# A change to a kernel

A Trainium2 kernel in raw Bass. Each change is traced through the code before it is run; then its result is given, and at the end why.

## The inputs

The reference program's inputs, by name, type and shape:

~~~text
L0_attn_x: float32 [2, 2048, 128]
L0_attn_Wq: float32 [128, 128]
L0_attn_Wk: float32 [128, 128]
L0_attn_Wv: float32 [128, 128]
L0_attn_Wo: float32 [128, 128]
L0_attn_Wf: float32 [16, 128]
L0_attn_delta: float32 [16]
L0_attn_norm_weight: float32 [128]
L0_ffn_Wr: float32 [8, 128]
L0_ffn_W1: float32 [8, 512, 128]
L0_ffn_W2: float32 [8, 128, 512]
L0_ffn_W3: float32 [8, 512, 128]
~~~

## The kernel

This version passes the check below. Parts that the changes do not touch are left out, as marked.

~~~python
from contextlib import ExitStack
import numpy as np
import concourse.bass as bass
from concourse import mybir
F32 = mybir.dt.float32
F16 = mybir.dt.float16
BF16 = mybir.dt.bfloat16
I32 = mybir.dt.int32
ALU = mybir.AluOpType
ACT = mybir.ActivationFunctionType
AX_X = mybir.AxisListType.X
P = 128
BATCH, SEQ, D = 2, 2048, 128
TOK = BATCH * SEQ
NCH = TOK // P
CPB = NCH // BATCH
H, HD = 16, 8
SUB = 64
NS = P // SUB
E, FF = 8, 512
FB = FF // P
R = E - 1
GRP = 4
NGRP = NCH // GRP
NBLK = NCH + R - 1
ROW = D + 1
LN_EPS, RMS_EPS = 1e-5, 1e-6
WS = 64.0
QS = 2.0 * WS
OS = QS * QS * WS
BIG = -1.0e30
DROWS = 3 * H + 3 * NS + SUB
NLB, NSEL = 3 * H, 3 * NS
COLS = {}
# ... lines 35 to 40 left out
NCONST = _at
NKEPT = COLS["smask"][1]
# ... lines 43 to 47 left out
    def put(name, v):
        a, b = COLS[name]
        c[:, a:b] = v
# ... lines 51 to 76 left out
    def bits(a):
        return (np.ascontiguousarray(a).view(np.uint32) >> 16).astype(np.uint16)
    return bits(left), bits(right.reshape(DROWS, H * SUB))
def build(nc, x, wqkv, wo, wrf, delta, nw, w13, w2, const, dleft, dright, out,
          qk_scr, lb_scr, xsort, ytok):
    dleft, dright = dleft.bitcast(BF16), dright.bitcast(BF16)
    with ExitStack() as ctx:
        def sb(name, shape, dt=F32):
            return ctx.enter_context(nc.sbuf_tensor(name, shape, dt))
        def sem(name):
            return ctx.enter_context(nc.semaphore(name))
        def wait(eng, s, value):
            if isinstance(value, int) and value <= 0:
                return
            eng.wait_ge(s, value)
        def at(eng, value):
            return value if isinstance(value, int) else eng.snap(value)
        def loop(eng, count, body, peel=1, start=0):
            for i in range(start, start + peel):
                body(i)
            if start + peel < count:
                with eng.Fori(start + peel, count) as i:
                    body(i)
        class Region:
            def __init__(self, name, kib):
                self.tensor, self.at, self.size = sb(name, [P, kib * 256]), 0, kib * 256
            def take(self, shape, dt=F32):
                per = 1 if dt in (F32, I32) else 2
                n = int(np.prod(shape[1:]))
                words = -(-n // per)
                a = self.at
                self.at += words
                assert self.at <= self.size, (self.at, self.size)
                v = self.tensor[0:shape[0], a:a + words]
                if dt != F32:
                    v = v.bitcast(dt)
                names = "abcd"[:len(shape) - 1]
                if len(shape) > 2:
                    v = v.rearrange(f"p ({' '.join(names)}) -> p {' '.join(names)}",
                                    **{k: m for k, m in zip(names[1:], shape[2:])})
                return v
            def again(self, at=0):
                self.at = at
        PS = ctx.enter_context(nc.psum_tensor("PS", [P, 8, 512], F32))
        kept_cst = sb("kept_cst", [P, NKEPT])
        w2_first = sb("w2_first", [P, FB, D])
        x_sb = sb("x_sb", [P, NCH, D])
        rows = sb("rows", [P, NCH, ROW])
        attn = rows[:, :, 0:D]
# ... lines 126 to 129 left out
        sdec = sb("sdec", [P, NCH, H])
        dec = sb("dec", [P, NCH * NS])
        small = sb("small", [P, 12, NCH])
        mean_var = sb("mean_var", [P, 2, GRP, 2])
        stats = sb("stats", [P, 2, GRP, 6])
        g0, g1, ssq, sdv, rstd = (small[:, k, :] for k in range(5))
        rmax, rsum, ptop, den, den2, oscore, slot = (small[:, k, :] for k in range(5, 12))
        slot_i = sb("slot_i", [P, NCH], I32)
        expert = sb("expert", [1, NBLK], I32)
        ids = sb("ids", [P, NBLK], I32)
        eps = sb("eps", [P, 3])
        eps_ln, eps_rms, one = eps[:, 0:1], eps[:, 1:2], eps[:, 2:3]
        wrf_sb = sb("wrf_sb", [P, E + H])
        delta_sb = sb("delta_sb", [P, H])
        nw_sb = sb("nw_sb", [P, 1])
# ... lines 145 to 147 left out
        Z = Region("Z", 48)
# ... lines 149 to 172 left out
        def cc(name):
            a, b = COLS[name]
            return kept_cst[:, a:b] if b <= NKEPT else early_cst[:, a - NKEPT:b - NKEPT]
        C = Region("C", 44)
# ... lines 177 to 197 left out
        o_sb = C.take([P, 2, D])
        squares = C.take([P, 2, D])
# ... lines 200 to 204 left out
        C.again()
        silu = C.take([P, 2, FF])
        hid = C.take([P, 2, FF])
        ysb = C.take([P, 2, D])
        yt = C.take([P, NCH, D])
        C.again(late)
        xrow = C.take([P, 2, ROW])
        xsh = C.take([P, 2, P], F16)
# ... lines 213 to 216 left out
            def __missing__(self, name):
                self[name] = sem(name)
                return self[name]
        S = Sems()
        NCONSTDMA = 4
        lg = PS[:, 2:4, :].rearrange("p b (c n) -> p (b c) n", n=2 * 512 // NCH)
        rank_ps = PS[:, 4, 0:NCH * R].rearrange("p (c e) -> p c e", e=R)
        ntok_ps = PS[:, 4, NCH * R:2 * NCH * R].rearrange("p (c e) -> p e c", e=R)
        def chunk(i, b, k=0):
            return ((b - k) % 2) * CPB + i + (b - k) // 2
        LEAD = 4
        NQ = 8
        def share(q):
            return slice(q * NCH // NQ, (q + 1) * NCH // NQ)
        block = ctx.enter_context(nc.Block())
        @block.sync
        def _(sp):
            def load_x(i):
                for u in range(4):
                    gs = bass.ds(at(sp, (4 * i + u) * GRP), GRP)
                    wait(sp, S[f"x_in{u}"], 16 * i)
                    sp.dma_start(x_sb[:, gs, :], x.rearrange("(c p) d -> p c d", p=P)[:, gs, :]
                                 ).then_inc(S[f"x_in{u}"], 16)
            loop(sp, NGRP // 4, load_x)
            def load_w(i):
                for u in range(4):
                    e = at(sp, 4 * i + u)
                    wait(sp, S["w_lo"], 4 * i + u - 3)
                    sp.dma_start(wstage[:, u, :, :], w13[:, bass.ds(e, 1)].rearrange("p o w f -> p (o w) f")
                                 ).then_inc(S[f"stage_in{u}"], 16)
# ... lines 247 to 255 left out
            def store_parts(g):
                v = g % 4
                sp.wait_ge(S["qk_hi"], 2 * g + 2)
                sp.wait_ge(S["qk_lo"], 2 * g + 2)
                if g == 4:
                    sp.wait_ge(S["qk_out0"], 16)
                    load_stack(0, 0)
                    for b in range(2):
                        load_exponents(chunk(0, b), b)
                sp.dma_start(qk_scr[g * GRP:(g + 1) * GRP].rearrange("c k r i -> r (c k) i"),
                             parts[:, v].rearrange("p c k i -> p (c k) i")).then_inc(S[f"qk_out{v}"], 16)
            def load_stack(cs, b):
                of_chunk = qk_scr[bass.ds(cs, 1)].rearrange("o k r i -> (o k) r i")
                sp.dma_start(qk_st[b][0:2 * HD], of_chunk.rearrange("(t k) (d h) i -> (k d) t (h i)", k=2, h=H)
                             ).then_inc(S[f"st_in{b}"], 16)
                sp.dma_start(qk_st[b][2 * HD:3 * HD], of_chunk[0::3].rearrange("t (d h) i -> d t (h i)", h=H)
                             ).then_inc(S[f"st_in{b}"], 16)
            def load_exponents(cs, b):
                sp.dma_start(dR[NLB:NLB + NSEL, b, :],
                             lb_scr[:, bass.ds(cs, 1)].rearrange("p o s h i -> (p o) s (h i)")
                             ).then_inc(S[f"dr_in{b}"], 16)
            def store_exponents():
                sp.wait_ge(S["lb_parts"], 3)
                for k in range(4):
                    for p in range(3):
                        sp.dma_start(lb_scr[p, 8 * k:8 * k + 8].rearrange("c s h i -> h (c s) i"),
                                     lbS[32 * k:32 * k + H, p, :].rearrange("p (n i) -> p n i", i=SUB)
                                     ).then_inc(S["lb_moved"], 16)
            def load_exponent_rows():
                sp.wait_ge(S["lb_moved"], 16 * 12)
                for p in range(3):
                    sp.dma_start(dL[p * H:(p + 1) * H].rearrange("p c (s i) -> p (c s) i", i=SUB),
                                 lb_scr[p].rearrange("c s h i -> h (c s) i")).then_inc(S["dl_in"], 16)
            for g in range(NGRP):
                store_parts(g)
                if g == 0:
                    store_exponents()
                if g == 1:
                    load_exponent_rows()
            def load_step(i):
                for b in range(2):
                    n, c = 2 * i + b, chunk(i, b)
# ... lines 298 to 310 left out
                        sp.wait_ge(S["qk_f32"], 2 * NGRP)
                    wait(sp, S["pe_i"], used)
                    sp.dma_start(q_now[:, b, :], qT[:, tok]).then_inc(S[f"q_in{b}"], 16)
            loop(sp, CPB, load_step)
            for b in range(2):
                sp.wait_ge(S[f"scattered{b}"], 16 * CPB)
            sp.wait_ge(S["pe_a"], 2 * NCH - 2)
            def load_rows(i):
                for u in range(2):
                    n = 2 * i + u
                    tok = bass.ds(at(sp, n * P), P)
                    wait(sp, S["xs_ps"], n - 1)
                    wait(sp, S["id_copied"], n - 1)
                    sp.dma_start(xrow[:, u, :], xsort[tok, :]).then_inc(S[f"xrow_in{u}"], 16)
            load_rows(0)
            for b in range(2):
                sp.wait_ge(S[f"q_in{b}"], 16 * CPB)
            sp.dma_start(w2_sb[:, 1:E], w2[:, 1:E]).then_inc(S["w2_in"], 16)
            loop(sp, NBLK // 2, load_rows, peel=0, start=1)
            for u in range(2):
                sp.wait_ge(S[f"y_out{u}"], 16 * (NBLK // 2))
            token_rows = [t[0:TOK].rearrange("(c p) d -> p c d", p=P) for t in (ytok, out)]
            for q in range(NQ):
                sp.dma_start(yt[:, share(q)], token_rows[0][:, share(q)]).then_inc(S[f"yt_in{q}"], 16)
            for q in range(NQ):
                sp.wait_ge(S["dve_out"], (q + 1) * NCH // NQ)
                sp.dma_start(token_rows[1][:, share(q)], yt[:, share(q)]).then_inc(S["stored"], 16)
            sp.wait_ge(S["stored"], 16 * NQ)
        @block.gpsimd
        def _(pool):
            pool.memset(zero, 0.0).then_inc(S["pool_init"], 1)
# ... lines 342 to 347 left out
            def low(i):
                for u in range(2):
                    g = 2 * i + u
                    cols = bass.ds(g * GRP * P, GRP * P)
                    pool.wait_ge(S["xnT_sb"], g + 1)
                    pool.wait_ge(S["xh_ready"], g + 1)
                    pool.tensor_tensor(xl[:, cols], xnT[:, u, :], xh[:, cols], ALU.subtract).then_inc(S["xl_ready"], 1)
            loop(pool, NGRP // 2, low)
            pool.dma_start(xsort.rearrange("(p n) r -> p n r", n=NBLK), zero).then_inc(S["init_out"], 16)
            pool.wait_ge(S["lbT_sb"], 1)
            pool.wait_ge(S["tot_ps"], 1)
# ... lines 359 to 361 left out
            def low_parts():
                def group(i):
                    for v in range(4):
                        g = 4 * i + v
                        cols = bass.ds(g * GRP * P, GRP * P)
                        wait(pool, S[f"qk_out{v}"], 16 * i)
                        for t, src in ((0, qT[:, cols]), (1, kT[:, v, :])):
                            pool.wait_ge(S["qk_hi"], 2 * g + 1 + t)
                            pool.tensor_tensor(parts[:, v, :, 1 + t, :], src.rearrange("p (c i) -> p c i", i=P),
                                               parts[:, v, :, 3 * t, :], ALU.subtract).then_inc(S["qk_lo"], 1)
                loop(pool, NGRP // 4, group)
            pool.wait_ge(S["const_in"], 16 * NCONSTDMA)
            pool.wait_ge(S["init_out"], 16)
            pool.wait_ge(S["slots"], 1)
            low_parts()
            pool.wait_ge(S["decays"], 3)
# ... lines 378 to 382 left out
            def scatter(n):
                b, c = n % 2, chunk(n // 2, n % 2)
                wait(pool, S[f"scattered{b}"], 16 * (n // 2))
                pool.indirect_dma_start(xsort, bass.IndirectOffsetOnAxis(ap=slot_i[:, c:c + 1], axis=0),
                                        rows[:, c, :], None).then_inc(S[f"scattered{b}"], 16)
            for n in range(NCH):
                b, c = n % 2, chunk(n // 2, n % 2)
                wait(pool, S["pe_u"], n - 1)
                pool.tensor_tensor(kd[:, b, :].rearrange("p (d h) -> p d h", h=H),
                                   k2[:, c, :].rearrange("p (d h) -> p d h", h=H),
                                   sdec[:, c, :].unsqueeze(1).broadcast_to([P, HD, H]),
                                   ALU.mult).then_inc(S["pool_kd"], 1)
                wait(pool, S["pe_av"], n - 1)
                pool.tensor_tensor(v2[:, b, :].rearrange("p (h s e) -> p h s e", s=NS, e=HD),
                                   v_sb[:, c, :].rearrange("p (h e) -> p h e", e=HD).unsqueeze(2)
                                   .broadcast_to([P, H, NS, HD]),
                                   cc("smask").unsqueeze(1).unsqueeze(3).broadcast_to([P, H, NS, HD]),
                                   ALU.mult).then_inc(S["pool_v2"], 1)
                for k in range(n + LEAD if n else 0, min(n + LEAD + 1, NCH)):
                    scatter(k)
            for n in range(NBLK):
                pool.wait_ge(S["y_sb"], n + 1)
                pool.wait_ge(S["id_copied"], n + 1)
                pool.indirect_dma_start(ytok, bass.IndirectOffsetOnAxis(ap=ids[:, n:n + 1], axis=0),
                                        ysb[:, n % 2, :], None).then_inc(S[f"y_out{n % 2}"], 16)
                c = n - LEAD
                if c == 0:
                    pool.wait_ge(S["rms"], 1)
                if 0 <= c < NCH:
                    pool.tensor_scalar(attn[:, c, :], attn[:, c, :], rstd[:, c:c + 1], None, ALU.mult
                                       ).then_inc(S["pool_attn"], 1)
                    pool.wait_ge(S["pool_attn"], c + 1)
                    pool.tensor_tensor(x_sb[:, c, :], x_sb[:, c, :], attn[:, c, :], ALU.add).then_inc(S["x_done"], 1)
        @block.scalar
        def _(act):
            for dst, src in ((kept_cst[:], const[:, 0:NKEPT]), (wrf_sb[:], wrf), (early_cst, const[:, NKEPT:NCONST]),
                             (delta_sb[:], delta.partition_broadcast(P))):
                act.dma_start(dst, src).then_inc(S["const_in"], 16)
            act.wait_ge(S["eps_set"], 3)
            def deviation(g):
                gs = slice(g * GRP, (g + 1) * GRP)
                act.wait_ge(S["ln_aggr"], g + 1)
                act.activation(sdv[:, gs], mean_var[:, g % 2, :, 1], ACT.Sqrt, bias=eps_ln).then_inc(S["ln_sd"], 1)
            deviation(0)
            for g in range(NGRP):
# ... lines 428 to 432 left out
                wait(act, S["xl_ready"], g - 1)
                act.activation(xnT[:, u, :], PS[:, u, :], ACT.Copy).then_inc(S["xnT_sb"], 1)
                act.activation(xh[:, g * GRP * P:(g + 1) * GRP * P], PS[:, u, :], ACT.Copy).then_inc(S["xh_ready"], 1)
                act.wait_ge(S[f"stage_in{g % 4}"], 16 * (g // 4) + 16)
                act.activation(w13h[:, g, :, 0, :], wstage[:, g % 4, :, :], ACT.Copy, scale=WS).then_inc(S["w_hi"], 1)
            act.wait_ge(S["weights_in"], 16 * 4)
            act.activation(wqh[:], wraw.rearrange("p w d -> p (w d)"), ACT.Copy, scale=WS).then_inc(S["wq_hi"], 1)
            act.wait_ge(S["forget_abs"], 1)
            act.activation(ze, ze, ACT.Exp).then_inc(S["forget_exp"], 1)
# ... lines 442 to 455 left out
            def exponent_part(p):
                act.wait_ge(S["lb_rest"], p)
                act.activation(lbS[:, p, :], lbT, ACT.Copy).then_inc(S["lb_parts"], 1)
# ... lines 459 to 483 left out
            def attend(i):
                for b in range(2):
                    n = 2 * i + b
                    known = isinstance(n, int)
                    def has(k):
                        return not known or 0 <= n - k < NCH
                    def decays(half):
                        act.wait_ge(S["pe_d"], 2 * n + half + 1)
                        wait(act, S["dve_p"], 2 * n + half - 1)
                        act.activation(ebuf[:, half, :], PS[:, 0, :], ACT.Exp).then_inc(S["act_e"], 1)
                    if has(0):
                        decays(0)
                    if has(3):
# ... lines 497 to 499 left out
                        act.activation(attn[:, bass.ds(chunk(i, b, 3), 1), :].rearrange("p o d -> p (o d)"),
                                       PS[:, 6 + u, 256:384], ACT.Copy).then_inc(S["act_attn"], 1)
                    if has(0):
                        decays(1)
                        act.wait_ge(S["g_a"], n + 1)
                        wait(act, S["g_y"], n - 1)
                        act.activation(hid0[:, b, :], PS[:, 2, :], ACT.Tanh, scale=0.5 / WS).then_inc(S["g_tanh"], 1)
                    if has(2):
                        wait(act, S["act_ss"], n - 3)
                        act.wait_ge(S["dve_o"], n - 1)
                        act.activation(squares[:, b, :], o_sb[:, b, :], ACT.Square,
                                       accum_out=ssq[:, bass.ds(chunk(i, b, 2), 1)]).then_inc(S["act_ss"], 1)
                        act.wait_ge(S["pe_t"], n - 1)
                        wait(act, S["pe_w"], n - 3)
                        act.activation(oT[:, b, :], PS[:, 4 + b, 384:512], ACT.Copy).then_inc(S["act_ot"], 1)
            act.wait_ge(S["lb_moved"], 16 * 12)
            act.wait_ge(S["qk_lo"], 2 * NGRP)
            act.wait_ge(S["k2_ready"], NGRP)
            def sorted_hi(n, u):
                act.wait_ge(S["xs_ps"], n + 1)
                wait(act, S["f_b"], n - 1)
                wait(act, S["xs_lo"], n - 1)
                act.activation(xsh[:, u, :], PS[:, u, 0:P], ACT.Copy).then_inc(S["xs_hi"], 1)
            loop(act, CPB, attend, peel=2)
            sorted_hi(0, 0)
            sorted_hi(1, 1)
            attend(CPB)
            act.wait_ge(S["pe_w"], NCH)
            act.wait_ge(S["scattered1"], 16 * CPB)
            act.activation(attn[:, NCH - 1, :], PS[:, 7, 256:384], ACT.Copy).then_inc(S["act_attn"], 1)
            def silu_of(n, u):
                act.wait_ge(S["f_a"], n + 1)
                wait(act, S["f_h"], n - 1)
                act.activation(silu[:, u, :], PS[:, 2 + 4 * u, :], ACT.Silu, scale=1.0 / WS).then_inc(S["f_silu"], 1)
            def y_copy(n, u, turn):
                act.wait_ge(S["f_y"], n + 1)
                wait(act, S[f"y_out{u}"], 16 * turn)
                act.activation(ysb[:, u, :], PS[:, 4 + u, 0:D], ACT.Copy).then_inc(S["y_sb"], 1)
            def routed(i):
                for v in range(2):
                    n, u = 2 * i + 1 + v, (1 + v) % 2
                    sorted_hi(n + 1, 1 - u)
                    silu_of(n, u)
                    y_copy(n - 1, 1 - u, i)
            act.wait_ge(S["dve_p"], 2 * NCH)
            silu_of(0, 0)
            routed(0)
            act.wait_ge(S["act_ss"], NCH)
            act.activation(sdv, ssq, ACT.Sqrt, scale=1.0 / D, bias=eps_rms).then_inc(S["rms_sd"], 1)
            loop(act, NBLK // 2 - 1, routed, start=1)
            silu_of(NBLK - 1, 1)
            y_copy(NBLK - 2, 0, NBLK // 2 - 1)
            y_copy(NBLK - 1, 1, NBLK // 2 - 1)
        @block.vector
        def _(dve):
            count = {}
            def link(ins, name):
                count[name] = count.get(name, 0) + 1
                ins.then_inc(S[name], 1)
                dve.wait_ge(S[name], count[name])
            dve.memset(eps_ln, LN_EPS).then_inc(S["eps_set"], 1)
            dve.memset(eps_rms, RMS_EPS * OS * OS).then_inc(S["eps_set"], 1)
            dve.memset(one, 1.0).then_inc(S["eps_set"], 1)
            dve.memset(lf[:, NCH * H:], 0.0)
            assert NGRP == E
# ... lines 565 to 577 left out
            def low_w(e):
                dve.wait_ge(S["w_hi"], e + 1)
                dve.scalar_tensor_tensor(w13h[:, e, :, 1, :], wstage[:, e % 4, :, :], WS, w13h[:, e, :, 0, :],
                                         ALU.mult, ALU.subtract).then_inc(S["w_lo"], 1)
            statistics(0)
            for g in range(NGRP):
# ... lines 584 to 602 left out
            link(dve.tensor_scalar(zm, zf, 0.0, None, ALU.min), "forget")
            dve.scalar_tensor_tensor(ze, zm, 2.0, zf, ALU.mult, ALU.subtract).then_inc(S["forget_abs"], 1)
            link(dve.tensor_copy(rl, lg[:, :, 0:E]), "router")
            link(dve.tensor_reduce(rmax, rl, AX_X, ALU.max), "router")
# ... lines 607 to 615 left out
            link(dve.scalar_tensor_tensor(den2, rsum, 1e-9, den, ALU.mult, ALU.max), "router")
            link(dve.reciprocal(den, den2), "router")
            dve.scalar_tensor_tensor(g0, rexp[:, :, 0], 0.5 / (WS * WS), den, ALU.mult, ALU.mult).then_inc(S["gates"], 1)
            dve.scalar_tensor_tensor(g1, ptop, 1.0 / WS, den, ALU.mult, ALU.mult).then_inc(S["gates"], 1)
            link(dve.tensor_tensor(eq, eq, cc("order").unsqueeze(1).broadcast_to([P, NCH, R]), ALU.mult), "router")
            link(dve.tensor_reduce(oscore, eq, AX_X, ALU.max), "router")
            dve.tensor_tensor(oh, eq, oscore.unsqueeze(2).broadcast_to([P, NCH, R]), ALU.is_equal).then_inc(S["onehot"], 1)
            dve.wait_ge(S["wq_hi"], 1)
            dve.wait_ge(S["weights_in"], 16 * 4)
            dve.scalar_tensor_tensor(wql[:], wraw.rearrange("p w d -> p (w d)"), WS, wqh[:],
                                     ALU.mult, ALU.subtract).then_inc(S["wq_lo"], 1)
            dve.tensor_scalar(wo_sb[:], wo_raw, nw_sb[:, 0:1], None, ALU.mult).then_inc(S["wo_ready"], 1)
            dve.wait_ge(S["rank_ps"], 1)
            link(dve.tensor_copy(tt, ntok_ps), "router")
# ... lines 630 to 673 left out
            dve.wait_ge(S["decays"], 3)
            dve.wait_ge(S["gates"], 2)
            dve.wait_ge(S["qk_lo"], 2 * NGRP)
            link(dve.memset(state[:, :, 0, :], 0.0), "state_zero")
            def finish(i, b):
                n = 2 * i + b
                u, c = (b - 1) % 2, chunk(i, b, 1)
                dve.wait_ge(S["pe_i"], n)
                dve.wait_ge(S["dve_s1"], n)
                dve.scalar_tensor_tensor(state[:, u, 0, :], state[:, u, 1, :], dec[:, bass.ds(c * NS + 1, 1)],
                                         um[:, u, 1, :], ALU.mult, ALU.add).then_inc(S["dve_s0"], 1)
                dve.wait_ge(S["pe_av"], n)
                wait(dve, S["dve_o"], n - 1)
                dve.tensor_tensor(o1.rearrange("p (h d) -> p h d", d=HD),
                                  PS[:, 4 + u, 256:384].rearrange("p (h d) -> p h d", d=HD),
                                  elb[:, bass.ds(c, 1), :].rearrange("p o h -> p (o h)").unsqueeze(2).broadcast_to([P, H, HD]),
                                  ALU.mult).then_inc(S["dve_o1"], 1)
                dve.wait_ge(S["dve_o1"], n)
                wait(dve, S["pe_t"], n - 2)
                wait(dve, S["act_ss"], n - 2)
                av = PS[0:SUB, 4 + u, 0:2 * D].rearrange("p (h s e) -> p h s e", s=NS, e=HD)
                for s in range(NS):
                    tok = slice(s * SUB, (s + 1) * SUB)
                    last = dve.tensor_tensor(o_sb[tok, u, :].rearrange("p (h e) -> p h e", e=HD),
                                             o1[tok, :].rearrange("p (h e) -> p h e", e=HD),
                                             av[:, :, s, :], ALU.add)
                last.then_inc(S["dve_o"], 1)
                dve.wait_ge(S["g_y"], n)
                cx = bass.ds(n - 1, 1)
                x_rows = x_sb[:, cx, :].rearrange("p o d -> p (o d)")
                dve.scalar_tensor_tensor(x_rows, PS[:, 6 + u, 384:512], g0[:, cx], x_rows,
                                         ALU.mult, ALU.add).then_inc(S["dve_y"], 1)
            def attend(i):
                for b in range(2):
                    n, c = 2 * i + b, chunk(i, b)
                    for half in range(2):
# ... lines 710 to 715 left out
                        dve.tensor_tensor(pbuf[:, b, half * 512:(half + 1) * 512], ebuf[:, half, :], PS[:, 1, :],
                                          ALU.mult).then_inc(S["dve_p"], 1)
                    dve.wait_ge(S["g_tanh"], n + 1)
                    dve.scalar_tensor_tensor(hid0[:, b, :], hid0[:, b, :], 1.0, PS[:, 2, :], ALU.add, ALU.mult
                                             ).then_inc(S["g_silu"], 1)
                    dve.wait_ge(S["g_silu"], n + 1)
                    dve.wait_ge(S["g_b"], n + 1)
                    dve.tensor_tensor(hid0[:, b, :], hid0[:, b, :], PS[:, 3, :], ALU.mult).then_inc(S["g_h"], 1)
                    dve.wait_ge(S["pe_u"], n + 1)
                    wait(dve, S["dve_s0"], n - 1)
                    dve.tensor_tensor(um[:, b].rearrange("p s (h e) -> p s h e", e=HD),
                                      PS[:, 6 + b, 0:2 * D].rearrange("p (h s e) -> p s h e", s=NS, e=HD),
                                      cc("hmask").unsqueeze(1).unsqueeze(3).broadcast_to([P, NS, H, HD]),
                                      ALU.mult).then_inc(S["dve_um"], 1)
                    dve.wait_ge(S["dve_um"], n + 1)
                    wait(dve, S["pe_i"], n - 1)
                    dve.scalar_tensor_tensor(state[:, b, 1, :], state[:, b, 0, :], dec[:, bass.ds(c * NS, 1)],
                                             um[:, b, 0, :], ALU.mult, ALU.add).then_inc(S["dve_s1"], 1)
                    if not (isinstance(n, int) and n == 0):
                        finish(i, b)
            def sorted_lo(n, u, turn):
                dve.wait_ge(S[f"xrow_in{u}"], 16 * turn + 16)
                dve.tensor_copy(ids[:, bass.ds(n, 1)], xrow[:, u, D:ROW].bitcast(I32)).then_inc(S["id_copied"], 1)
                dve.wait_ge(S["xs_hi"], n + 1)
                wait(dve, S["f_b"], n - 1)
                dve.tensor_tensor(xsl[:, u, :], PS[:, u, 0:P], xsh[:, u, :], ALU.subtract).then_inc(S["xs_lo"], 1)
# ... lines 742 to 745 left out
            def hidden(n, u):
                dve.wait_ge(S["f_silu"], n + 1)
                dve.wait_ge(S["f_b"], n + 1)
                wait(dve, S["f_y"], n - 1)
                dve.tensor_tensor(hid[:, u, :], silu[:, u, :], PS[:, 3 + 4 * u, :], ALU.mult).then_inc(S["f_h"], 1)
            def routed(i):
                for v in range(2):
                    n, u = 2 * i + 1 + v, (1 + v) % 2
                    sorted_lo(n + 1, 1 - u, i + 1)
                    hidden(n, u)
            hidden(0, 0)
            routed(0)
            dve.wait_ge(S["rms_sd"], 1)
            dve.reciprocal(rstd, sdv).then_inc(S["rms"], 1)
            loop(dve, NBLK // 2 - 1, routed, peel=0, start=1)
            hidden(NBLK - 1, 1)
            dve.wait_ge(S["x_done"], NCH)
            for q in range(NQ):
                dve.wait_ge(S[f"yt_in{q}"], 16)
                for c in range(NCH)[share(q)]:
                    dve.scalar_tensor_tensor(yt[:, c, :], yt[:, c, :], g1[:, c:c + 1], x_sb[:, c, :],
                                             ALU.mult, ALU.add).then_inc(S["dve_out"], 1)
        @block.tensor
        def _(pe):
            def mm(out_, lhsT, rhs, start=True, stop=True):
                return pe.matmul(out_, lhsT, rhs, start=start, stop=stop)
            def split_product(out_, a_hi, a_lo, b_hi, b_lo):
                mm(out_, a_hi, b_hi, True, False)
                mm(out_, a_hi, b_lo, False, False)
                return mm(out_, a_lo, b_hi, False, True)
# ... lines 776 to 830 left out
            def up(e, w, bank, hi, lo):
                for f in range(FB):
                    cols = slice(f * P, (f + 1) * P)
                    wt = [w13h[:, bass.ds(e, 1), w, part, cols].rearrange("p o f -> p (o f)") for part in range(2)]
                    last = split_product(PS[:, bank, cols], wt[0], wt[1], hi, lo)
                return last
            def down(weights, hidden, out_):
                for f in range(FB):
                    last = mm(out_, hidden[:, f * P:(f + 1) * P], weights[:, f, :], f == 0, f == FB - 1)
                return last
# ... lines 841 to 849 left out
            def step(i, b):
                n = 2 * i + b
                known = isinstance(n, int)
                def has(k):
                    return not known or 0 <= n - k < NCH
                u = 1 - b
                if has(0):
                    def weights(half):
                        pe.wait_ge(S[f"dr_in{b}"], 16 * i + 16)
                        wait(pe, S["act_e"], 2 * n + half)
                        mm(PS[:, 0, :], dL[:, bass.ds(chunk(i, b), 1), :].rearrange("p o t -> p (o t)"),
                           dR[:, b, half * 512:(half + 1) * 512]).then_inc(S["pe_d"], 1)
                        pe.wait_ge(S[f"st_in{b}"], 32 * i + 32)
                        wait(pe, S["dve_p"], 2 * n + half)
                        for h in range(half * H // 2, (half + 1) * H // 2):
                            for s in range(NS):
                                sub = slice(s * SUB, (s + 1) * SUB)
                                tok = slice(h * P + s * SUB, h * P + (s + 1) * SUB)
                                last = mm(PS[sub, 1, (h % 8) * SUB:(h % 8 + 1) * SUB],
                                          qk_st[b][:, 1, tok], qk_st[b][:, 0, tok])
                        last.then_inc(S["pe_a"], 1)
                    weights(0)
                    tok = bass.ds(n * P, P)
                    wait(pe, S["g_silu"], n)
                    up(0, 0, 2, xh[:, tok], xl[:, tok]).then_inc(S["g_a"], 1)
                    wait(pe, S["g_h"], n)
                    up(0, 1, 3, xh[:, tok], xl[:, tok]).then_inc(S["g_b"], 1)
                    weights(1)
                if has(2):
                    pe.wait_ge(S["dve_o"], n - 1)
                    wait(pe, S["act_ot"], n - 3)
                    pe.transpose(PS[:, 4 + b, 384:512], o_sb[:, b, :], cc("ident")).then_inc(S["pe_t"], 1)
                if has(0):
                    pe.wait_ge(S["pool_kd"], n + 1)
                    pe.wait_ge(S["pool_v2"], n + 1)
                    wait(pe, S["dve_um"], n - 1)
                    wait(pe, S["act_attn"], n - 3)
                    wait(pe, S["dve_y"], n - 1)
                    mm(PS[:, 6 + b, 0:2 * D], kd[:, b, :], v2[:, b, :]).then_inc(S["pe_u"], 1)
                if has(1):
# ... lines 890 to 911 left out
            def attend(i):
                for b in range(2):
                    step(i, b)
            def turn_rows(n, u, turn):
                pe.wait_ge(S[f"xrow_in{u}"], 16 * turn + 16)
                wait(pe, S["xs_lo"], n - 1)
                pe.transpose(PS[:, u, 0:P], xrow[:, u, 0:D], cc("ident")).then_inc(S["xs_ps"], 1)
            UNROLL = 12
            block_expert = [pe.alloc_register(f"block_expert{k}") for k in range(UNROLL + 1)]
            def experts_of(n, count):
                pe.load(block_expert[:count], expert[0:1, bass.ds(n, count)])
                return [pe.snap(reg, min_val=1, max_val=E - 1) for reg in block_expert[:count]]
            def up_routed(n, u, e):
                pe.wait_ge(S["xs_hi"], n + 1)
                pe.wait_ge(S["xs_lo"], n + 1)
                wait(pe, S["f_silu"], n - 1)
                wait(pe, S["f_h"], n - 1)
                for w in range(2):
                    up(e, w, 2 + 4 * u + w, xsh[:, u, :], xsl[:, u, :]).then_inc(S["f_" + "ab"[w]], 1)
            def down_routed(n, u, e):
                pe.wait_ge(S["f_h"], n + 1)
                wait(pe, S["y_sb"], n - 1)
                down(w2_sb[:, bass.ds(e, 1)].rearrange("p o f d -> p (o f) d"), hid[:, u, :], PS[:, 4 + u, 0:D]
                     ).then_inc(S["f_y"], 1)
# ... lines 936 to 947 left out
            def routed(i):
                for v in range(UNROLL):
                    n, u = UNROLL * i + 1 + v, (1 + v) % 2
                    turn_rows(n + 1, 1 - u, UNROLL // 2 * i + (v + 2) // 2)
                    if v == 0:
                        e = experts_of(UNROLL * i, UNROLL + 1)
                    up_routed(n, u, e[v + 1])
                    down_routed(n - 1, 1 - u, e[v])
# ... lines 956 to 961 left out
def kernel(L0_attn_x, L0_attn_Wq, L0_attn_Wk, L0_attn_Wv, L0_attn_Wo, L0_attn_Wf, L0_attn_delta,
# ... lines 963 to 980 left out
    }
    nc = bacc.Bacc("TRN2", target_bir_lowering=False, num_devices=1)
    args = [nc.dram_tensor(n, a.shape, mybir.dt.from_np(a.dtype), kind="ExternalInput").ap() for n, a in arrays.items()]
    args.append(nc.dram_tensor("out", (TOK, D), F32, kind="ExternalOutput").ap())
    for n, shape, dt in (("qk_scr", (NCH, 4, D, P), F16), ("lb_scr", (3, NCH, NS, H, SUB), BF16),
                         ("xsort", (NBLK * P, ROW), F32), ("ytok", (TOK + NBLK * P, D), F32)):
        args.append(nc.dram_tensor(n, shape, dt, kind="Internal").ap())
    build(nc, *args)
    r = run_bass_kernel_spmd(nc, [arrays], core_ids=[0])
    return np.asarray(r.results[0]["out"]).reshape(BATCH, SEQ, D)
~~~

## The check

Each version is built for the chip and then run in the instruction-level simulator with its race detector on. The run must end, and the outputs must be finite and agree with the reference within bounds. A version can fail by a data race, a semaphore race, a deadlock, NaN or inf, wrong values, a read of memory that it has not written, or a refusal by the build. The simulator fills memory that was never written with NaN and refuses most reads of bytes that still belong to an earlier tile. The race detector takes semaphore waits and drains, with what follows from them, as order. Queue order serves between TensorE's matmuls and transposes, except in the row-tile case below; on another engine it does not order a compute instruction's write after an earlier compute instruction's read, whatever the distance. It also counts as data races, when nothing orders them, two engines on one PSUM bank and 32-partition quadrant, reads included; two matmuls from different row tiles of one tiling mode into one bank and quadrant; and two Pool instructions in which different Q7 cores both read or both write the same 16 partitions, the cores being counted from each operand's start partition. A wait on an engine's compute instruction covers its earlier compute instructions. Most reads of SBUF or PSUM bytes last written under another tensor's name are refused, padding included.

## Change 1, to the kernel above

~~~diff
--- before.py
+++ after.py
@@ -23,7 +23,7 @@
 GRP = 4
 NGRP = NCH // GRP
 NBLK = NCH + R - 1
-ROW = D + 1
+ROW = D + 2
 LN_EPS, RMS_EPS = 1e-5, 1e-6
 WS = 64.0
 QS = 2.0 * WS
@@ -78,7 +78,7 @@
         return (np.ascontiguousarray(a).view(np.uint32) >> 16).astype(np.uint16)
     return bits(left), bits(right.reshape(DROWS, H * SUB))
 def build(nc, x, wqkv, wo, wrf, delta, nw, w13, w2, const, dleft, dright, out,
-          qk_scr, lb_scr, xsort, ytok):
+          qk_scr, lb_scr, xsort):
     dleft, dright = dleft.bitcast(BF16), dright.bitcast(BF16)
     with ExitStack() as ctx:
         def sb(name, shape, dt=F32):
@@ -130,6 +130,7 @@
         sdec = sb("sdec", [P, NCH, H])
         dec = sb("dec", [P, NCH * NS])
         small = sb("small", [P, 12, NCH])
+        gate_sb = sb("gate_sb", [P, NBLK])
         mean_var = sb("mean_var", [P, 2, GRP, 2])
         stats = sb("stats", [P, 2, GRP, 6])
         g0, g1, ssq, sdv, rstd = (small[:, k, :] for k in range(5))
@@ -138,7 +139,7 @@
         expert = sb("expert", [1, NBLK], I32)
         ids = sb("ids", [P, NBLK], I32)
         eps = sb("eps", [P, 3])
-        eps_ln, eps_rms, one = eps[:, 0:1], eps[:, 1:2], eps[:, 2:3]
+        eps_ln, minus_half, one = eps[:, 0:1], eps[:, 1:2], eps[:, 2:3]
         wrf_sb = sb("wrf_sb", [P, E + H])
         delta_sb = sb("delta_sb", [P, H])
         nw_sb = sb("nw_sb", [P, 1])
@@ -205,8 +206,7 @@
         C.again()
         silu = C.take([P, 2, FF])
         hid = C.take([P, 2, FF])
-        ysb = C.take([P, 2, D])
-        yt = C.take([P, NCH, D])
+        ysb = C.take([P, 4, D])
         C.again(late)
         xrow = C.take([P, 2, ROW])
         xsh = C.take([P, 2, P], F16)
@@ -225,9 +225,7 @@
         def chunk(i, b, k=0):
             return ((b - k) % 2) * CPB + i + (b - k) // 2
         LEAD = 4
-        NQ = 8
-        def share(q):
-            return slice(q * NCH // NQ, (q + 1) * NCH // NQ)
+        YBUF, STORE_LAG = 4, 6
         block = ctx.enter_context(nc.Block())
         @block.sync
         def _(sp):
@@ -311,7 +309,15 @@
                         sp.wait_ge(S["qk_f32"], 2 * NGRP)
                     wait(sp, S["pe_i"], used)
                     sp.dma_start(q_now[:, b, :], qT[:, tok]).then_inc(S[f"q_in{b}"], 16)
-            loop(sp, CPB, load_step)
+                    if not (isinstance(n, int) and n < STORE_LAG):
+                        store_base(n - STORE_LAG, at(sp, chunk(i, b, STORE_LAG)))
+            def store_base(n, c):
+                sp.wait_ge(S["x_done"], n + 1)
+                sp.dma_start(out[bass.ds(c * P, P), :], x_sb[:, bass.ds(c, 1), :].rearrange("p o d -> p (o d)")
+                             ).then_inc(S["base_out"], 16)
+            loop(sp, CPB, load_step, peel=STORE_LAG // 2)
+            for n in range(NCH - STORE_LAG, NCH):
+                store_base(n, chunk(n // 2, n % 2))
             for b in range(2):
                 sp.wait_ge(S[f"scattered{b}"], 16 * CPB)
             sp.wait_ge(S["pe_a"], 2 * NCH - 2)
@@ -327,15 +333,9 @@
                 sp.wait_ge(S[f"q_in{b}"], 16 * CPB)
             sp.dma_start(w2_sb[:, 1:E], w2[:, 1:E]).then_inc(S["w2_in"], 16)
             loop(sp, NBLK // 2, load_rows, peel=0, start=1)
-            for u in range(2):
-                sp.wait_ge(S[f"y_out{u}"], 16 * (NBLK // 2))
-            token_rows = [t[0:TOK].rearrange("(c p) d -> p c d", p=P) for t in (ytok, out)]
-            for q in range(NQ):
-                sp.dma_start(yt[:, share(q)], token_rows[0][:, share(q)]).then_inc(S[f"yt_in{q}"], 16)
-            for q in range(NQ):
-                sp.wait_ge(S["dve_out"], (q + 1) * NCH // NQ)
-                sp.dma_start(token_rows[1][:, share(q)], yt[:, share(q)]).then_inc(S["stored"], 16)
-            sp.wait_ge(S["stored"], 16 * NQ)
+            for u in range(YBUF):
+                sp.wait_ge(S[f"y_out{u}"], 16 * len(range(u, NBLK, YBUF)))
+            sp.wait_ge(S["base_out"], 16 * NCH)
         @block.gpsimd
         def _(pool):
             pool.memset(zero, 0.0).then_inc(S["pool_init"], 1)
@@ -371,6 +371,7 @@
                                                parts[:, v, :, 3 * t, :], ALU.subtract).then_inc(S["qk_lo"], 1)
                 loop(pool, NGRP // 4, group)
             pool.wait_ge(S["const_in"], 16 * NCONSTDMA)
+            pool.wait_ge(S["eps_set"], 3)
             pool.wait_ge(S["init_out"], 16)
             pool.wait_ge(S["slots"], 1)
             low_parts()
@@ -385,6 +386,20 @@
                 wait(pool, S[f"scattered{b}"], 16 * (n // 2))
                 pool.indirect_dma_start(xsort, bass.IndirectOffsetOnAxis(ap=slot_i[:, c:c + 1], axis=0),
                                         rows[:, c, :], None).then_inc(S[f"scattered{b}"], 16)
+            def add_attention(n):
+                c = chunk(n // 2, n % 2)
+                col = slice(c, c + 1)
+                pool.wait_ge(S["act_ss"], n + 1)
+                pool.tensor_scalar(ssq[:, col], ssq[:, col], RMS_EPS * OS * OS, None, ALU.add).then_inc(S["ms"], 1)
+                pool.wait_ge(S["ms"], n + 1)
+                pool.tensor_tensor(rstd[:, col], ssq[:, col], minus_half, ALU.pow).then_inc(S["rms"], 1)
+                pool.wait_ge(S["rms"], n + 1)
+                pool.wait_ge(S["act_attn"], n + 1)
+                pool.tensor_scalar(attn[:, c, :], attn[:, c, :], rstd[:, c:c + 1], None, ALU.mult
+                                   ).then_inc(S["pool_attn"], 1)
+                pool.wait_ge(S["pool_attn"], n + 1)
+                pool.wait_ge(S["dve_y"], n + 1)
+                pool.tensor_tensor(x_sb[:, c, :], x_sb[:, c, :], attn[:, c, :], ALU.add).then_inc(S["x_done"], 1)
             for n in range(NCH):
                 b, c = n % 2, chunk(n // 2, n % 2)
                 wait(pool, S["pe_u"], n - 1)
@@ -400,19 +415,17 @@
                                    ALU.mult).then_inc(S["pool_v2"], 1)
                 for k in range(n + LEAD if n else 0, min(n + LEAD + 1, NCH)):
                     scatter(k)
+                if n >= LEAD:
+                    add_attention(n - LEAD)
+            for n in range(NCH - LEAD, NCH):
+                add_attention(n)
+            pool.wait_ge(S["base_out"], 16 * NCH)
             for n in range(NBLK):
                 pool.wait_ge(S["y_sb"], n + 1)
                 pool.wait_ge(S["id_copied"], n + 1)
-                pool.indirect_dma_start(ytok, bass.IndirectOffsetOnAxis(ap=ids[:, n:n + 1], axis=0),
-                                        ysb[:, n % 2, :], None).then_inc(S[f"y_out{n % 2}"], 16)
-                c = n - LEAD
-                if c == 0:
-                    pool.wait_ge(S["rms"], 1)
-                if 0 <= c < NCH:
-                    pool.tensor_scalar(attn[:, c, :], attn[:, c, :], rstd[:, c:c + 1], None, ALU.mult
-                                       ).then_inc(S["pool_attn"], 1)
-                    pool.wait_ge(S["pool_attn"], c + 1)
-                    pool.tensor_tensor(x_sb[:, c, :], x_sb[:, c, :], attn[:, c, :], ALU.add).then_inc(S["x_done"], 1)
+                pool.indirect_dma_start(out, bass.IndirectOffsetOnAxis(ap=ids[:, n:n + 1], axis=0),
+                                        ysb[:, n % YBUF, :], None, compute_op=ALU.add
+                                        ).then_inc(S[f"y_out{n % YBUF}"], 16)
         @block.scalar
         def _(act):
             for dst, src in ((kept_cst[:], const[:, 0:NKEPT]), (wrf_sb[:], wrf), (early_cst, const[:, NKEPT:NCONST]),
@@ -507,7 +520,7 @@
                     if has(2):
                         wait(act, S["act_ss"], n - 3)
                         act.wait_ge(S["dve_o"], n - 1)
-                        act.activation(squares[:, b, :], o_sb[:, b, :], ACT.Square,
+                        act.activation(squares[:, b, :], o_sb[:, b, :], ACT.Square, scale=D ** -0.5,
                                        accum_out=ssq[:, bass.ds(chunk(i, b, 2), 1)]).then_inc(S["act_ss"], 1)
                         act.wait_ge(S["pe_t"], n - 1)
                         wait(act, S["pe_w"], n - 3)
@@ -531,25 +544,25 @@
                 act.wait_ge(S["f_a"], n + 1)
                 wait(act, S["f_h"], n - 1)
                 act.activation(silu[:, u, :], PS[:, 2 + 4 * u, :], ACT.Silu, scale=1.0 / WS).then_inc(S["f_silu"], 1)
-            def y_copy(n, u, turn):
+            def y_copy(n, v, turn):
                 act.wait_ge(S["f_y"], n + 1)
-                wait(act, S[f"y_out{u}"], 16 * turn)
-                act.activation(ysb[:, u, :], PS[:, 4 + u, 0:D], ACT.Copy).then_inc(S["y_sb"], 1)
+                act.wait_ge(S["id_copied"], n + 1)
+                wait(act, S[f"y_out{v}"], 16 * turn)
+                act.activation(ysb[:, v, :], PS[:, 4 + v % 2, 0:D], ACT.Copy, scale=gate_sb[:, bass.ds(n, 1)]
+                               ).then_inc(S["y_sb"], 1)
             def routed(i):
-                for v in range(2):
-                    n, u = 2 * i + 1 + v, (1 + v) % 2
+                for v in range(YBUF):
+                    n, u = YBUF * i + 1 + v, (1 + v) % 2
                     sorted_hi(n + 1, 1 - u)
                     silu_of(n, u)
-                    y_copy(n - 1, 1 - u, i)
+                    y_copy(n - 1, v, i)
             act.wait_ge(S["dve_p"], 2 * NCH)
             silu_of(0, 0)
-            routed(0)
-            act.wait_ge(S["act_ss"], NCH)
-            act.activation(sdv, ssq, ACT.Sqrt, scale=1.0 / D, bias=eps_rms).then_inc(S["rms_sd"], 1)
-            loop(act, NBLK // 2 - 1, routed, start=1)
+            assert NBLK % YBUF == 2
+            loop(act, (NBLK - 2) // YBUF, routed, peel=2)
             silu_of(NBLK - 1, 1)
-            y_copy(NBLK - 2, 0, NBLK // 2 - 1)
-            y_copy(NBLK - 1, 1, NBLK // 2 - 1)
+            y_copy(NBLK - 2, 0, NBLK // YBUF)
+            y_copy(NBLK - 1, 1, NBLK // YBUF)
         @block.vector
         def _(dve):
             count = {}
@@ -558,7 +571,7 @@
                 ins.then_inc(S[name], 1)
                 dve.wait_ge(S[name], count[name])
             dve.memset(eps_ln, LN_EPS).then_inc(S["eps_set"], 1)
-            dve.memset(eps_rms, RMS_EPS * OS * OS).then_inc(S["eps_set"], 1)
+            dve.memset(minus_half, -0.5).then_inc(S["eps_set"], 1)
             dve.memset(one, 1.0).then_inc(S["eps_set"], 1)
             dve.memset(lf[:, NCH * H:], 0.0)
             assert NGRP == E
@@ -616,7 +629,7 @@
             link(dve.scalar_tensor_tensor(den2, rsum, 1e-9, den, ALU.mult, ALU.max), "router")
             link(dve.reciprocal(den, den2), "router")
             dve.scalar_tensor_tensor(g0, rexp[:, :, 0], 0.5 / (WS * WS), den, ALU.mult, ALU.mult).then_inc(S["gates"], 1)
-            dve.scalar_tensor_tensor(g1, ptop, 1.0 / WS, den, ALU.mult, ALU.mult).then_inc(S["gates"], 1)
+            dve.scalar_tensor_tensor(rows[:, :, D + 1], ptop, 1.0 / WS, den, ALU.mult, ALU.mult).then_inc(S["gates"], 1)
             link(dve.tensor_tensor(eq, eq, cc("order").unsqueeze(1).broadcast_to([P, NCH, R]), ALU.mult), "router")
             link(dve.tensor_reduce(oscore, eq, AX_X, ALU.max), "router")
             dve.tensor_tensor(oh, eq, oscore.unsqueeze(2).broadcast_to([P, NCH, R]), ALU.is_equal).then_inc(S["onehot"], 1)
@@ -699,7 +712,7 @@
                                              av[:, :, s, :], ALU.add)
                 last.then_inc(S["dve_o"], 1)
                 dve.wait_ge(S["g_y"], n)
-                cx = bass.ds(n - 1, 1)
+                cx = bass.ds(c, 1)
                 x_rows = x_sb[:, cx, :].rearrange("p o d -> p (o d)")
                 dve.scalar_tensor_tensor(x_rows, PS[:, 6 + u, 384:512], g0[:, cx], x_rows,
                                          ALU.mult, ALU.add).then_inc(S["dve_y"], 1)
@@ -735,7 +748,8 @@
                         finish(i, b)
             def sorted_lo(n, u, turn):
                 dve.wait_ge(S[f"xrow_in{u}"], 16 * turn + 16)
-                dve.tensor_copy(ids[:, bass.ds(n, 1)], xrow[:, u, D:ROW].bitcast(I32)).then_inc(S["id_copied"], 1)
+                dve.tensor_copy(gate_sb[:, bass.ds(n, 1)], xrow[:, u, D + 1:ROW])
+                dve.tensor_copy(ids[:, bass.ds(n, 1)], xrow[:, u, D:D + 1].bitcast(I32)).then_inc(S["id_copied"], 1)
                 dve.wait_ge(S["xs_hi"], n + 1)
                 wait(dve, S["f_b"], n - 1)
                 dve.tensor_tensor(xsl[:, u, :], PS[:, u, 0:P], xsh[:, u, :], ALU.subtract).then_inc(S["xs_lo"], 1)
@@ -754,17 +768,8 @@
                     sorted_lo(n + 1, 1 - u, i + 1)
                     hidden(n, u)
             hidden(0, 0)
-            routed(0)
-            dve.wait_ge(S["rms_sd"], 1)
-            dve.reciprocal(rstd, sdv).then_inc(S["rms"], 1)
-            loop(dve, NBLK // 2 - 1, routed, peel=0, start=1)
+            loop(dve, NBLK // 2 - 1, routed)
             hidden(NBLK - 1, 1)
-            dve.wait_ge(S["x_done"], NCH)
-            for q in range(NQ):
-                dve.wait_ge(S[f"yt_in{q}"], 16)
-                for c in range(NCH)[share(q)]:
-                    dve.scalar_tensor_tensor(yt[:, c, :], yt[:, c, :], g1[:, c:c + 1], x_sb[:, c, :],
-                                             ALU.mult, ALU.add).then_inc(S["dve_out"], 1)
         @block.tensor
         def _(pe):
             def mm(out_, lhsT, rhs, start=True, stop=True):
@@ -869,7 +874,7 @@
                                           qk_st[b][:, 1, tok], qk_st[b][:, 0, tok])
                         last.then_inc(S["pe_a"], 1)
                     weights(0)
-                    tok = bass.ds(n * P, P)
+                    tok = bass.ds(chunk(i, b) * P, P)
                     wait(pe, S["g_silu"], n)
                     up(0, 0, 2, xh[:, tok], xl[:, tok]).then_inc(S["g_a"], 1)
                     wait(pe, S["g_h"], n)
@@ -981,10 +986,10 @@
     }
     nc = bacc.Bacc("TRN2", target_bir_lowering=False, num_devices=1)
     args = [nc.dram_tensor(n, a.shape, mybir.dt.from_np(a.dtype), kind="ExternalInput").ap() for n, a in arrays.items()]
-    args.append(nc.dram_tensor("out", (TOK, D), F32, kind="ExternalOutput").ap())
+    args.append(nc.dram_tensor("out", (TOK + NBLK * P, D), F32, kind="ExternalOutput").ap())
     for n, shape, dt in (("qk_scr", (NCH, 4, D, P), F16), ("lb_scr", (3, NCH, NS, H, SUB), BF16),
-                         ("xsort", (NBLK * P, ROW), F32), ("ytok", (TOK + NBLK * P, D), F32)):
+                         ("xsort", (NBLK * P, ROW), F32)):
         args.append(nc.dram_tensor(n, shape, dt, kind="Internal").ap())
     build(nc, *args)
     r = run_bass_kernel_spmd(nc, [arrays], core_ids=[0])
-    return np.asarray(r.results[0]["out"]).reshape(BATCH, SEQ, D)
+    return np.asarray(r.results[0]["out"])[:TOK].reshape(BATCH, SEQ, D)
~~~

### Trace

1. The diff, in order.
 - `ROW` goes from D+1 to D+2 = 130; `xsort` and `rows` widen. `ytok` is dropped and `out` gets TOK+NBLK*P rows.
 - New `gate_sb` [P, NBLK]; `eps_rms` becomes `minus_half`; `yt` is removed; `ysb` has 4 slots.
 - SP: `store_base` inside `load_step` and after it (`x_done`, `base_out`); peel 3; the final yt/out traffic is removed.
 - Pool: wait on `eps_set`, `add_attention` per chunk (`ms`, `rms`, `pool_attn`, `x_done`), scatter with `compute_op=ALU.add`.
 - ACT: `Square` scaled, `y_copy` with gate scale and 4 slots, the `rms_sd` sqrt removed.
 - DVE: gates written to `rows[:, :, D+1]`, `cx` by chunk, gate copy, the final sum removed.
 - PE: `tok` by chunk. Host: slice `[:TOK]`.

2. Gate path. DVE writes `rows[:, :, D + 1]` with the `gates` increment, before the rank work on the same engine. Pool waits `slots` before scattering. The setting of `slots` lies in left-out lines, but `rank_ps`, which DVE awaits for it, comes after the gates in DVE's stream. The row load lands under `xrow_in`, then `gate_sb` is copied, then `ids` with `id_copied`. Does the uncounted gate copy escape the reload of `xrow`? A wait on an engine's compute instruction covers its earlier compute instructions, and SP waits `id_copied` n-1 before slot n%2 is refilled. Closed. `y_copy` waits `id_copied` n+1 before reading `gate_sb[:, n]`; a [P,1] fp32 scale operand is a legal ACTIVATE operand by the Trainium skill's ScalarE page.

3. Slots of `ysb`. ACT `routed` runs (38-2)/4 = 9 trips. Trip 0 copies blocks 0..3 to slots 0..3 with turn 0; trip 1 copies block 4 to slot 0 after `y_out0` >= 16; trip 8 copies 32..35. Blocks 36 and 37 use slots 0 and 1 with turn 38//4 = 9, so 144, and slots 0 and 1 have had 9 scatters then. The end counts are 10, 10, 9, 9. PSUM bank 4 + v%2 equals the parity that PE uses. Closed.

4. Chunk order in the MLP. PE now takes `chunk(i, b) * P` for step n, and `finish` uses c = `chunk(i, b, 1)` for step n-1, both for `g0` and `x_sb`. Step 1 (i=0, b=1) finishes chunk 0; step 2 (i=1, b=0) finishes chunk CPB+0 = 16, which is step 1's chunk. Consistent.

5. `add_attention(n)`. It waits `act_ss` n+1 before altering `ssq[:, col]`, `ms`, `rms`, `act_attn` and `pool_attn` between dependent Pool instructions, and `dve_y` before `x_sb`. Mean by `scale=D ** -0.5`, then + eps*OS², then power -0.5: the same value as reciprocal of sqrt. `minus_half` is written under `eps_set`, which Pool awaits. Operands are all SBUF. The Trainium skill does not say whether Pool takes a power operation.

6. Steady state, iteration n = 10 on Pool: after kd/v2(10), `add_attention(6)` waits `act_attn` 7, set in ACT step 9, `act_ss` 7, set in step 8, and `dve_y` 7, set in step 7. None of these needs Pool iteration 11. SP at n = 10 runs `store_base(4)` with `x_done` 5, set by Pool iteration 8. The loads for those steps are earlier in SP's stream. `chunk(i, b, 6)` at i=5, b=0 gives 2, which is chunk(2,0). No cycle in the middle.

7. The end of the SP stream. After `loop(sp, CPB, load_step, peel=STORE_LAG // 2)` the last in-loop store is n = 31-6 = 25. Then `for n in range(NCH - STORE_LAG, NCH): store_base(n, ...)` runs n = 26..31, each behind `sp.wait_ge(S["x_done"], n + 1)`. Only afterwards come the `scattered` waits and `load_rows(0)`. Can `x_done` reach 32 without `load_rows(0)`?

8. ACT's tail reads `loop(act, CPB, attend, peel=2)`, then `sorted_hi(0, 0)`, `sorted_hi(1, 1)`, then `attend(CPB)`. The loop ends at step 31. There `has(3)` copies attention for 28, so `act_attn` = 29; `has(2)` squares 29, so `act_ss` = 30. Next, `sorted_hi(0, 0)` does `act.wait_ge(S["xs_ps"], 1)`.

9. Who raises `xs_ps`? `turn_rows` on PE, behind `pe.wait_ge(S[f"xrow_in{u}"], 16 * turn + 16)`. `xrow_in0` is raised by `load_rows` on SP alone, and its first call is after the six `store_base` calls. It reads `xsort`, so it also stands behind the `scattered` waits.

10. Pool: `add_attention(28)` can pass with `act_attn` 29 and `act_ss` 29, giving `x_done` 29. `add_attention(29)` needs `act_attn` >= 30, from ACT's `attend(CPB)` at step 32. SP passes `store_base(28)` (29) and stands at `store_base(29)` for `x_done` 30.

11. The ring: SP waits `x_done` 30 → Pool waits `act_attn` 30 → ACT stands at `sorted_hi(0, 0)` for `xs_ps` 1 → PE's first transpose waits `xrow_in0` 16 → `load_rows(0)` stands behind SP's wait. Could another printed instruction break it? The only other `act_attn` increment is for chunk NCH-1, after `attend(CPB)`. The left-out part of `load_step` precedes the scatter waits, and the printed `load_rows` has an `xrow_in` count that the turns match exactly, so no extra load fits. The ring holds. In the old code SP went from `load_step` to `load_rows` without `x_done`, and `x_done` was made later.

12. Remaining place: padding rows. The scatter with add reads rows of `out` past TOK, where `store_base` writes nothing. If padding ids point there, those reads would meet unwritten bytes. The ids come from left-out lines, and this scatter is behind `base_out` 512, which the ring never lets through. `base_out` itself is awaited only at its full total, so shared increments are harmless.

13. Ranking. The ring of step 11 uses only printed queue order and counts, so it occurs on every schedule, before any accumulating scatter. The possible unwritten read is met later, and a build refusal of the power operation has no support. Expected: the run stops with SP, Pool, ACT and PE waiting on each other at the hand-over from attention to the routed blocks.

Verdict before the run: it deadlocks (chance of passing: 4 in 100).

### Result

The version deadlocked.

~~~text
DeadlockException: Deadlock detected!
simulate(): machine quiescent with 18 timeline(s) still parked — deadlock:
  core 0 I-1523: parked on SemWait { wait: SyncWait { sync_type: semaphore, id: 134, ant_name: Some("xs_ps"), wait_mode: sem_ge_imm, wait_value: Some(1), wait_reg: None }, receive_overhead_ns: 8 }
  core 0 I-2320: parked on SemWait { wait: SyncWait { sync_type: semaphore, id: 136, ant_name: Some("xrow_in0"), wait_mode: sem_ge_imm, wait_value: Some(16), wait_reg: None }, receive_overhead_ns: 7 }
  core 0 I-280: parked on SemWait { wait: SyncWait { sync_type: semaphore, id: 130, ant_name: Some("x_done"), wait_mode: sem_ge_imm, wait_value: Some(30), wait_reg: None }, receive_overhead_ns: 0 }
[cut]
~~~

## Trying a fix

Step 11 found this ring. The message shows it: the `x_done` wait for 30 is SP's `store_base(29)`, the `xs_ps` wait for 1 is ACT's `sorted_hi(0, 0)`, and the `xrow_in0` wait for 16 is for `load_rows(0)`; the rest is cut. The last stores must follow `load_rows(0)` but precede the later row loads.

~~~diff
--- before.py
+++ after.py
@@ -317,6 +317,4 @@
                              ).then_inc(S["base_out"], 16)
             loop(sp, CPB, load_step, peel=STORE_LAG // 2)
-            for n in range(NCH - STORE_LAG, NCH):
-                store_base(n, chunk(n // 2, n % 2))
             for b in range(2):
                 sp.wait_ge(S[f"scattered{b}"], 16 * CPB)
@@ -333,4 +331,6 @@
                 sp.wait_ge(S[f"q_in{b}"], 16 * CPB)
             sp.dma_start(w2_sb[:, 1:E], w2[:, 1:E]).then_inc(S["w2_in"], 16)
+            for n in range(NCH - STORE_LAG, NCH):
+                store_base(n, chunk(n // 2, n % 2))
             loop(sp, NBLK // 2, load_rows, peel=0, start=1)
             for u in range(YBUF):
~~~

`load_rows(0)` feeds both transposes that ACT awaits before `attend(CPB)`, so `x_done` can reach 32. ACT asks for block 2 only later, so the stores may precede the other loads, and `base_out` still reaches 512 before Pool's first accumulating scatter. Left-out PE lines likely keep that order too. The hidden risks are the power operation on Pool and accumulation into rows of `out` past `TOK`, which no store writes. Chance of passing: 72 in 100.

The patched version passed the check.

The run confirms that the moved loop breaks the ring; the patched version was not run on a chip. The patch cures the fault; `load_rows(1)` still stands behind the wait for `x_done` 32, as in change 1. "but precede the later row loads" is too strong: `load_rows(1)` waits at most for `xs_ps` 2 and `id_copied` 2, so it could likely go first. The forecast's PE order was a guess at left-out lines.

## Why change 1 failed

The rule comes from the code: each engine's stream stops at its wait, and a ring closes when every such wait stands before the increment that another engine in it needs. In the first kernel SP went from `load_step` to `load_rows` without any `x_done` wait, and `x_done` was produced during the routed blocks. A chip would hang too (not run).

The trace in hindsight. The verdict was right, by the right cause. Steps 7 to 11 decided it, and the recount agrees with them. Step 2 rested on left-out lines for where `slots` is set. The call sites of `turn_rows` for the first two blocks are left out too, but every call of it waits for `xrow_in` before its transpose, and the parked `xrow_in0` wait bears out step 9. The patched version keeps the Pool power operation of step 5, so the build accepts it. It also keeps the accumulating scatter of step 12, so the check does not object to the padding rows there; a chip is not settled by that.

To carry over. When a store on a load queue waits for a result, check whether that result needs, directly or through other engines' waits, a load that stands later on the same queue, and count the semaphore at the hand-over.
